# A change to a kernel

A Trainium2 kernel in Tile for eight cores. Each change is traced through the code before it is run; then its result is given, and at the end why.

## The inputs

From the reference program:

~~~python
kernel_name = 'mk_adj_ffn_d1_adj_r2_57984c'
~~~

The reference program's inputs, by name, type and shape, before any split over the cores:

~~~text
x: bfloat16 [4096, 128]
adj: bfloat16 [4096, 4096]
L0_gnn_kernel: bfloat16 [128, 128]
L0_gnn_bias: bfloat16 [128]
L0_gnn_beta: bfloat16 [4096]
L0_ffn_Wr: bfloat16 [128, 64]
L0_ffn_br: bfloat16 [64]
L0_ffn_W1: bfloat16 [64, 128, 256]
L0_ffn_b1: bfloat16 [64, 256]
L0_ffn_W2: bfloat16 [64, 256, 128]
L0_ffn_b2: bfloat16 [64, 128]
~~~

## The kernel

This version passes the check below.

~~~python
from concourse import mybir, bass
from concourse.libnrt import PhysicalAddress, get_dma_mask_from_physical, logical_to_physical_core_id
from concourse.masks import make_identity, make_upper_triangular
A = mybir.AluOpType
F = mybir.ActivationFunctionType
bf = mybir.dt.bfloat16
i32 = mybir.dt.int32
f32 = mybir.dt.float32
u32 = mybir.dt.uint32
C = 16
YW = 130
def input_shard_spec():
    rows = ("core_a", "core_b", "hbm")
    return {"x": (rows, None), "adj": (rows, None), "L0_gnn_beta": (rows,)}
def kernel(tc, ins, outs):
    nc = tc.nc
    out = outs[0]
    groups = [list(range(8))]
    with (
        tc.sbuf_pool(name="const", bufs=1) as cst,
        tc.sbuf_pool(name="work", bufs=1) as sb,
        tc.psum_pool(name="ps", bufs=1) as ps,
    ):
        gk = cst.tile([128, 128], bf, name="gk")
        x_lin = sb.tile([128, 4, 128], bf, name="x_lin")
        x_own = sb.tile([128, 4, 128], bf, name="x_own")
        adj = [sb.tile([128, 4096], bf, name=f"adj{t}") for t in range(2)]
        av = ins["adj"][0:256, :].rearrange("(p t) j -> p t j", t=2)
        def load_adj(q, t, h):
            q.dma_start(out=adj[t][:, h * 2048:(h + 1) * 2048], in_=av[:, t, h * 2048:(h + 1) * 2048])
        nc.scalar.dma_start(out=gk[:], in_=ins["L0_gnn_kernel"][:, :])
        nc.sync.dma_start(out=x_lin[:], in_=ins["x"].rearrange("(b p) f -> p b f", p=128))
        nc.scalar.preload_act_table_set("natural_log_exp_and_others")
        load_adj(nc.sync, 0, 0)
        nc.sync.dma_start(out=x_own[:].rearrange("p (h t) f -> p h t f", t=2), in_=ins["x"].rearrange("(h p t) f -> p h t f", h=2, t=2))
        beta_bf = cst.tile([128, 4], bf, name="beta_bf")
        nc.sync.dma_start(out=beta_bf[:].rearrange("p (h t) -> p h t", t=2), in_=ins["L0_gnn_beta"].rearrange("(h p t) -> p h t", h=2, t=2))
        wr_bf = cst.tile([128, 64], bf, name="wr_bf")
        nc.sync.dma_start(out=wr_bf[:], in_=ins["L0_ffn_Wr"][:, :])
        load_adj(nc.sync, 0, 1)
        nc.sync.dma_start(out=adj[1][:, 0:512], in_=av[:, 1, 0:512])
        gb = cst.tile([128, 128], bf, name="gb")
        def small_loads():
            nc.vector.memset(gb[0:1, 0:1], 0.0)
            nc.sync.dma_start(out=gb[:], in_=ins["L0_gnn_bias"][:].unsqueeze(0).to_broadcast([128, 128]))
            nc.sync.dma_start(out=br_bf[:], in_=ins["L0_ffn_br"][:].unsqueeze(0).to_broadcast([128, 64]))
            nc.sync.dma_start(out=b1r[:], in_=ins["L0_ffn_b1"][own8, :])
            nc.sync.dma_start(out=b2r[:], in_=ins["L0_ffn_b2"][own8, :])
        br_bf = cst.tile([128, 64], bf, name="br_bf")
        b1r = cst.tile([8, 256], bf, name="b1r")
        b2r = cst.tile([8, 128], bf, name="b2r")
        w1 = [cst.tile([128, n, 256], bf, name=f"w1{k}") for k, n in enumerate((2, 6))]
        w2 = cst.tile([128, 8, 2, 128], bf, name="w2")
        sp_pid = nc.sync.partition_id()
        own8 = bass.ds(sp_pid * 8, 8)
        act_pid = nc.scalar.partition_id()
        def load_w1():
            nc.scalar.dma_start(out=w1[0][:], in_=ins["L0_ffn_W1"][bass.ds(act_pid * 8, 2), :, :].rearrange("e d h -> d e h"))
        def load_w2():
            nc.gpsimd.memset(w1[1][0:1, 0, 0:1], 0.0)
            nc.gpsimd.memset(w2[0:1, 0, 0, 0:1], 0.0)
            nc.sync.dma_start(out=w1[1][:], in_=ins["L0_ffn_W1"][bass.ds(sp_pid * 8 + 2, 6), :, :].rearrange("e d h -> d e h"))
            nc.sync.dma_start(out=w2[:], in_=ins["L0_ffn_W2"][own8, :, :].rearrange("e (p k) f -> p e k f", k=2))
        tailb = ps.tile([128, 4, 128], f32, name="tailb")
        turn = [0]
        own_tail = []
        def tail(w=128, b=0):
            if b == 2:
                if not own_tail:
                    own_tail.append(ps.tile([128, 4, 128], f32, name="pt", bufs=3))
                t = own_tail[0]
            else:
                t = tailb
            turn[0] += 1
            return t[:, turn[0] % 4, 0:w]
        def bank():
            return ps.tile([128, 512], f32, name="acc", bufs=2)
        warm = cst.tile([128, 128], bf, name="warm")
        idb = cst.tile([128, 128], bf, name="idb")
        eps = cst.tile([128, 1], f32, name="eps")
        cen = cst.tile([128, 128], bf, name="cen")
        idf = cst.tile([128, 128], f32, name="idf")
        tri = cst.tile([128, 128], bf, name="tri")
        iota_e = cst.tile([128, 64], f32, name="iota_e")
        iota_e1 = cst.tile([1, 64], f32, name="iota_e1")
        iota_c = cst.tile([128, 8, C, 8], bf, name="iota_c")
        ysend = sb.tile([128, 4, YW], bf, name="ysend")
        yself = sb.tile([128, 4, YW], bf, name="yself")
        def spin(n):
            idle = bank()
            for i in range(n):
                nc.tensor.matmul(idle[:, 0:128], lhsT=warm[:], rhs=warm[:], start=True, stop=True)
        def constants():
            nc.vector.memset(warm[:], 0.0)
            make_identity(nc, idb[:])
            nc.vector.memset(eps[:], 1e-5)
            nc.vector.memset(one[:], 1.0)
            nc.vector.memset(ysend[:, :, 128:YW], 1.0)
            for h in range(2):
                nc.gpsimd.memset(ev[h][:], 0.0)
            nc.vector.memset(yself[:, :, 128:YW], 1.0)
            spin(16)
            nc.vector.tensor_scalar(cen[:], idb[:], -1.0 / 128, None, op0=A.add)
        def more_constants():
            nc.gpsimd.tensor_copy(idf[:], idb[:])
            make_upper_triangular(nc, tri[:])
            nc.gpsimd.iota(iota_c[:], [[0, 8], [1, C], [0, 8]], base=1, channel_multiplier=0, allow_small_or_imprecise_dtypes=True)
            nc.gpsimd.iota(iota_e1[:], [[1, 64]], base=1, channel_multiplier=0, allow_small_or_imprecise_dtypes=True)
            nc.gpsimd.iota(iota_e[:], [[1, 64]], base=0, channel_multiplier=0, allow_small_or_imprecise_dtypes=True)
        def rstd_of(out_ap, var_ap):
            nc.scalar.activation(out_ap, var_ap, F.Ln, bias=eps[:, 0:1])
            nc.scalar.activation(out_ap, out_ap, F.Exp, scale=-0.5)
        yall = sb.tile([128, 8, 4 * YW], bf, name="yall")
        mk = lambda n: [sb.tile([128, 8, 2, C, 8], bf, name=f"{n}{h}") for h in range(2)]
        rx, sx, ry, sy = mk("rx"), mk("sx"), mk("ry"), mk("sy")
        ob = [sb.tile([128, 2, 128], bf, name=f"ob{h}") for h in range(2)]
        ev = [sb.tile([128, 8, 256], bf, name=f"ev{h}") for h in range(2)]
        flat = lambda t: t[:].rearrange("p r t c e -> p r (t c e)")
        xb = sb.tile([128, 4, 128], f32, name="xb")
        mv = sb.tile([128, 12, 2], f32, name="mv")
        rs = sb.tile([128, 12], f32, name="rs")
        kh = cst.tile([128, 128], bf, name="kh")
        kl = cst.tile([128, 128], bf, name="kl")
        wrc = cst.tile([128, 64], f32, name="wrc")
        xT = sb.tile([128, 512], bf, name="xT")
        def times_k(dst, cols, scale):
            pks = [ps.tile([128, 512], f32, name=n, bufs=2)[:, 0:128] for n in ("mm", "mm", "acc", "acc")]
            for b, pk in enumerate(pks):
                nc.tensor.matmul(pk, lhsT=cols(b), rhs=kh[:], start=True, stop=False)
            for b in (0, 2, 1, 3):
                nc.tensor.matmul(pks[b], lhsT=cols(b), rhs=kl[:], start=False, stop=True)
            for b, pk in enumerate(pks):
                if b >= 2:
                    nc.scalar.activation(dst[:, b, 0:128], pk, F.Copy, scale=scale[:, b:b + 1])
                else:
                    nc.vector.tensor_scalar(dst[:, b, 0:128], pk, scale[:, b:b + 1], None, op0=A.mult)
        def four_stats(src, k):
            st = sb.tile([128, 4, 6], f32, name="st4", bufs=2)
            for b in range(4):
                nc.vector.bn_stats(st[:, b, :], src[:, b, :])
            for b in range(4):
                nc.vector.bn_aggr(mv[:, k + b, :], st[:, b, :])
        def own():
            pxT = ps.tile([128, 4, 128], bf, name="pt", bufs=3)
            pkc = tail()
            for b in range(4):
                nc.tensor.transpose(pxT[:, b, :], x_lin[:, b, :], idb[:])
            nc.tensor.matmul(pkc, lhsT=cen[:], rhs=gk[:], start=True, stop=True)
            nc.scalar.copy(xT[:], pxT[:].rearrange("p b q -> p (b q)"))
            st = sb.tile([128, 4, 6], f32, name="st4", bufs=2)
            for b in range(4):
                nc.vector.bn_stats(st[:, b, :], x_lin[:, b, :])
            nc.vector.tensor_copy(kh[:], pkc)
            for b in range(4):
                nc.vector.bn_aggr(mv[:, b, :], st[:, b, :])
            nc.vector.tensor_tensor(kl[:], pkc, kh[:], op=A.subtract)
            rstd_of(rs[:, 0:4], mv[:, 0:4, 1])
            times_k(ysend, lambda b: xT[:, b * 128:(b + 1) * 128], rs[:, 0:4])
        def own_self():
            four_stats(x_own, 8)
            rstd_of(rs[:, 8:12], mv[:, 8:12, 1])
            times_k(yself, lambda b: xT[:].rearrange("f (h p t) -> f h t p", h=2, t=2)[:, b // 2, b % 2, :], rs[:, 8:12])
        beta = cst.tile([128, 4], f32, name="beta")
        br = cst.tile([128, 64], f32, name="br")
        dbeta = cst.tile([128, 4, 128], bf, name="dbeta")
        def own_rest():
            pw = tail(64)
            nc.tensor.matmul(pw, lhsT=cen[:], rhs=wr_bf[:], start=True, stop=True)
            nc.vector.tensor_copy(beta[:], beta_bf[:])
            for b in range(4):
                nc.vector.tensor_scalar(dbeta[:, b, :], idb[:], beta[:, b:b + 1], None, op0=A.mult)
            nc.vector.tensor_copy(wrc[:], pw)
            for b in range(4):
                nc.vector.tensor_tensor(xb[:, b, :], x_own[:, b, :], gb[:], op=A.add)
            nc.vector.tensor_copy(br[:], br_bf[:])
        aT = [sb.tile([128, 32, 128], bf, name=f"aT{t}") for t in range(2)]
        aT1 = sb.tile([128, 32, 256], bf, name="aTh")
        def T(b, g, dve):
            pt = ps.tile([128, 8, 128], bf, name="pt", bufs=3)
            for k in range(8):
                n = g * 8 + k
                nc.tensor.transpose(pt[:, k, :], adj[b][:, n * 128:(n + 1) * 128], idb[:])
            if dve:
                nc.vector.tensor_copy(aT[b][:, g * 8:(g + 1) * 8, :], pt[:])
            else:
                nc.scalar.copy(aT[b][:, g * 8:(g + 1) * 8, :], pt[:])
        def transposed_load(g):
            nc.sync.dma_start_transpose(aT1[:, g * 8:(g + 1) * 8, :], ins["adj"][256:512, g * 1024:(g + 1) * 1024])
        x1 = sb.tile([128, 4, 128], f32, name="x1")
        zb = sb.tile([128, 4, 128], bf, name="zb")
        sc = sb.tile([128, 4], f32, name="sc")
        ms = sb.tile([128, 4], f32, name="ms")
        S = [sb.tile([128, 8, C, 8], bf, name=f"S{b}") for b in range(4)]
        SG = [sb.tile([128, 8, C, 8], bf, name=f"SG{b}") for b in range(4)]
        m8 = sb.tile([128, 4, 8], f32, name="m8")
        lg = sb.tile([128, 4, 64], f32, name="lg")
        oh = sb.tile([128, 4, 2, 64], bf, name="oh")
        gt = sb.tile([128, 4, 64], bf, name="gt")
        gt2 = sb.tile([128, 4, 2, 64], bf, name="gt2")
        g = sb.tile([128, 3, 4], f32, name="g")
        gg = sb.tile([128, 4, 2], f32, name="gg")
        i8 = sb.tile([128, 4, 8], u32, name="i8")
        idx = sb.tile([128, 4, 2], f32, name="idx")
        one = cst.tile([128, 1], f32, name="one")
        sel = sb.tile([128, 4, 64], bf, name="sel")
        posm = sb.tile([128, 4, 64], bf, name="posm")
        accs = {}
        def Q(b, q):
            if q == 0:
                accs[b] = bank()
            pa = accs[b][:, 0:129]
            for n in range(q * 8, q * 8 + 8):
                r, c = divmod(n, 4)
                w = aT[b][:, n, :] if b < 2 else aT1[:, n, :].rearrange("p (q t) -> p t q", t=2)[:, b - 2, :]
                nc.tensor.matmul(pa, lhsT=w, rhs=yall[:, r, c * YW:c * YW + 129], start=(n == 0), stop=False)
            if q == 3:
                nc.tensor.matmul(pa, lhsT=dbeta[:, b, :], rhs=yself[:, b, 0:129], start=False, stop=True)
        def s0a(b):
            s0r(b), s0x(b)
        def s0r(b):
            nc.vector.reciprocal(sc[:, b:b + 1], accs[b][:, 128:129])
        def s0x(b):
            pa = accs.pop(b)
            nc.vector.scalar_tensor_tensor(x1[:, b, :], pa[:, 0:128], sc[:, b:b + 1], xb[:, b, :], op0=A.mult, op1=A.add)
        sts = {}
        def s0b(b):
            sts[b] = sb.tile([128, 6], f32, name="st", bufs=4)
            nc.vector.bn_stats(sts[b][:], x1[:, b, :])
        def s0c(b):
            nc.vector.bn_aggr(mv[:, 4 + b, :], sts.pop(b)[:])
        def s0(b):
            s0a(b), s0b(b), s0c(b)
        def over_slots(ap):
            return ap.rearrange("p (r e) -> p r e", r=8).unsqueeze(2).to_broadcast([128, 8, C, 8])
        pls = {}
        def s1a(b):
            pz = tail(128, b)
            nc.tensor.transpose(pz, x1[:, b, :], idf[:])
            pls[b] = sb.tile([128, 128], f32, name="xT1", bufs=2)
            nc.scalar.copy(pls[b][:], pz)
        def s1b(b):
            k = 4 + b
            rstd_of(rs[:, k:k + 1], mv[:, k, 1:2])
        def zs(b):
            k = 4 + b
            nc.gpsimd.tensor_scalar(zb[:, b, :], x1[:, b, :], mv[:, k, 0:1], rs[:, k:k + 1], op0=A.subtract, op1=A.mult)
        def zshift(b):
            k = 4 + b
            nc.gpsimd.tensor_scalar(ms[:, b:b + 1], mv[:, k, 0:1], rs[:, k:k + 1], -1.0, op0=A.mult, op1=A.mult)
        def zs_act(b):
            k = 4 + b
            nc.scalar.activation(zb[:, b, :], x1[:, b, :], F.Identity, bias=ms[:, b:b + 1], scale=rs[:, k:k + 1])
        def s1(b):
            s1a(b), s1b(b), zs(b)
        def s2a(b):
            pl = tail(64, b)
            nc.tensor.matmul(pl, lhsT=pls.pop(b)[:], rhs=wrc[:], start=True, stop=True)
            pls[b] = pl
        def s2b(b):
            k = 4 + b
            nc.vector.scalar_tensor_tensor(lg[:, b, :], pls.pop(b), rs[:, k:k + 1], br[:], op0=A.mult, op1=A.add)
        def s2c(b):
            nc.vector.max(m8[:, b, :], lg[:, b, :])
        def s2d(b):
            nc.vector.tensor_scalar(sel[:, b, :], lg[:, b, :], m8[:, b, 1:2], None, op0=A.is_ge)
        def s2(b):
            s2a(b), s2b(b), s2c(b), s2d(b)
        def s3a(b):
            pr = tail(64, b)
            nc.tensor.matmul(pr, lhsT=tri[:], rhs=sel[:, b, :], start=True, stop=True)
            pls[b] = pr
        def s3b(b):
            nc.vector.tensor_tensor(posm[:, b, :], pls.pop(b), sel[:, b, :], op=A.mult)
        def s3c(b, rr=slice(0, 8)):
            nc.vector.tensor_tensor(S[b][:, rr], iota_c[:, rr], over_slots(posm[:, b, :])[:, rr], op=A.is_equal)
        def s3(b):
            s3a(b), s3b(b), s3c(b)
        def s4(b, on_dve=(False, False)):
            h, t = divmod(b, 2)
            for g in range(2):
                pd = bank() if b == 3 else ps.tile([128, 512], f32, name="mm", bufs=2)
                nc.tensor.matmul(pd[:], lhsT=zb[:, b, :],
                                 rhs=S[b][:, g * 4:(g + 1) * 4].rearrange("p r c e -> p (r c e)"), start=True, stop=True)
                d = sx[h][:, g * 4:(g + 1) * 4, t].rearrange("p r c e -> p r (c e)")
                if on_dve[g]:
                    nc.vector.tensor_copy(d, pd[:].rearrange("p (r f) -> p r f", r=4))
                else:
                    nc.scalar.copy(d, pd[:].rearrange("p (r f) -> p r f", r=4))
        G = [sb.tile([128, 8, 128], bf, name=f"G{b}") for b in range(4)]
        def pick(h, eng):
            bs = slice(2 * h, 2 * h + 2)
            for b in (2 * h, 2 * h + 1):
                nc.vector.max_index(i8[:, b, :], m8[:, b, :], lg[:, b, :])
            eng.tensor_copy(idx[:, bs], i8[:, bs, 0:2])
            eng.tensor_tensor(
                oh[:, bs].rearrange("p t k e -> p (t k) e"),
                iota_e[:].unsqueeze(1).to_broadcast([128, 4, 64]),
                idx[:, bs].rearrange("p t k -> p (t k)").unsqueeze(2).to_broadcast([128, 4, 64]),
                op=A.is_equal,
            )
            nc.vector.tensor_tensor(g[:, 0, bs], m8[:, bs, 1], m8[:, bs, 0], op=A.subtract)
        def gates(h):
            gate_lo(h), gate_ln(h), gate_hi(h)
        def gate_lo(h):
            bs = slice(2 * h, 2 * h + 2)
            nc.scalar.activation(g[:, 1, bs], g[:, 0, bs], F.Exp)
        def gate_ln(h):
            bs = slice(2 * h, 2 * h + 2)
            nc.scalar.activation(g[:, 2, bs], g[:, 1, bs], F.Ln, bias=one[:, 0:1])
        def gate_hi(h):
            bs = slice(2 * h, 2 * h + 2)
            nc.scalar.activation(gg[:, bs, 0], g[:, 2, bs], F.Exp, scale=-1.0)
            nc.gpsimd.tensor_tensor(gg[:, bs, 1], g[:, 1, bs], gg[:, bs, 0], op=A.mult)
            nc.gpsimd.tensor_tensor(
                gt2[:, bs].rearrange("p t k e -> p (t k) e"),
                oh[:, bs].rearrange("p t k e -> p (t k) e"),
                gg[:, bs].rearrange("p t k -> p (t k)").unsqueeze(2).to_broadcast([128, 4, 64]),
                op=A.mult,
            )
            nc.gpsimd.tensor_tensor(gt[:, bs], gt2[:, bs, 0, :], gt2[:, bs, 1, :], op=A.add)
        def gated(b, eng, rr=slice(0, 8)):
            eng.tensor_tensor(SG[b][:, rr], S[b][:, rr], over_slots(gt[:, b, :])[:, rr], op=A.mult)
        pgs = {}
        def gate_turned(b, rr=range(8)):
            if b not in pgs:
                pgs[b] = ps.tile([128, 8, 128], bf, name="tailb") if b in (0, 1, 3) else ps.tile([128, 8, 128], bf, name="pt", bufs=3)
            for r in rr:
                nc.tensor.transpose(pgs[b][:, r, :], SG[b][:, r].rearrange("p c e -> p (c e)"), idb[:])
        def gate_out(b, eng):
            pg = pgs.pop(b)
            if eng is nc.scalar:
                eng.copy(G[b][:], pg[:])
            else:
                eng.tensor_copy(G[b][:], pg[:])
        def prep_gate(b, eng):
            gate_turned(b), gate_out(b, eng)
        bT = cst.tile([128, 3, 8], f32, name="bT")
        def biases():
            pb = ps.tile([128, 3, 8], bf, name="pt", bufs=3)
            for k in range(2):
                nc.tensor.transpose(pb[:, k, :], b1r[:].rearrange("e (h k) -> e k h", k=2)[:, k, :], idb[0:8, 0:8])
            nc.tensor.transpose(pb[:, 2, :], b2r[:], idb[0:8, 0:8])
            nc.vector.tensor_copy(bT[:], pb[:])
        hTs = {}
        phs = {}
        def EA(h, e, act):
            EAm(h, e), EAe(h, e, act)
        def EAm(h, e):
            mvg = rx[h][:, :, :, :, e].rearrange("p r t c -> p (r t c)")
            ph = ps.tile([128, 2, 256], f32, name="pt", bufs=3)
            w1e = w1[e > 1][:, e - 2 * (e > 1), :].rearrange("p (m k) -> p k m", k=2)
            for k in range(2):
                nc.tensor.matmul(ph[:, k, :], lhsT=w1e[:, k, :], rhs=mvg, start=True, stop=True)
            phs[h, e] = ph
        def EAe(h, e, act):
            ph = phs.pop((h, e))
            hT = sb.tile([128, 2, 256], bf, name="hT", bufs=6)
            for k in range(2):
                if act:
                    nc.scalar.activation(hT[:, k, :], ph[:, k, :], F.Relu, bias=bT[:, k, e:e + 1])
                else:
                    nc.vector.tensor_scalar(hT[:, k, :], ph[:, k, :], bT[:, k, e:e + 1], 0.0, op0=A.add, op1=A.max)
            hTs[h, e] = hT
        def EB(h, e, act, beside=None):
            hT = hTs.pop((h, e))
            whole = bank() if e % 2 else ps.tile([128, 512], f32, name="mm", bufs=2)
            py, pf = whole[:, 0:256], whole[:, 256:257]
            for k in range(2):
                nc.tensor.matmul(py, lhsT=w2[:, e, k, :], rhs=hT[:, k, :], start=(k == 0), stop=(k == 1))
            if beside:
                beside(pf)
            d = sy[h][:, :, :, :, e].rearrange("p r t c -> p (r t c)")
            if not act:
                nc.vector.tensor_scalar(d, py, bT[:, 2, e:e + 1], None, op0=A.add)
            else:
                nc.scalar.activation(d, py, F.Identity, bias=bT[:, 2, e:e + 1])
            if beside is sum_tokens:
                nc.vector.tensor_copy(excess[:], pf)
            return pf
        ybs = {}
        def CT(b, split=True):
            h, t = divmod(b, 2)
            yb = sb.tile([128, 8, 128], bf, name="yb", bufs=2)
            parts = []
            for name, bufs, rr in (("pt", 3, range(0, 5)), ("mm", 2, range(5, 8))) if split else (("pt", 3, range(0, 8)),):
                py = ps.tile([128, len(rr), 128], bf, name=name, bufs=bufs)
                for j, r in enumerate(rr):
                    nc.tensor.transpose(py[:, j, :], ry[h][:, r, t].rearrange("p c e -> p (c e)"), idb[:])
                parts.append(py)
            ybs[b] = yb, parts
        def CE(b):
            yb, parts = ybs[b]
            if len(parts) == 1:
                nc.vector.tensor_copy(yb[:], parts[0][:])
            else:
                nc.vector.tensor_copy(yb[:, 0:5, :], parts[0][:])
                nc.scalar.copy(yb[:, 5:8, :], parts[1][:])
            ybs[b] = yb
        def set_flag(pf):
            nc.vector.tensor_scalar(flag[:], pf[0:1], 1.0, None, op0=A.min)
        pos = {}
        def CM(b):
            pos[b] = po = bank()[:, 0:128]
            yb = ybs.pop(b)
            for i, r in enumerate(range(8)):
                nc.tensor.matmul(po, lhsT=G[b][:, r, :], rhs=yb[:, r, :], start=(i == 0), stop=(i == 7))
        def CA(b):
            h, t = divmod(b, 2)
            nc.vector.tensor_tensor(ob[h][:, t, :], pos.pop(b), x1[:, b, :], op=A.add)
        cmax = sb.tile([1, 64], f32, name="cmax")
        ov = sb.tile([1, 64], f32, name="ov")
        past = sb.tile([128, 256], bf, name="past")
        excess = sb.tile([128, 1], f32, name="excess")
        flag = sb.tile([1, 1], i32, name="flag")
        cnt = sb.tile([1, 1], f32, name="cnt")
        nov = sb.tile([1, 1], i32, name="nov")
        def counts():
            pc = bank()[0:1, 0:256]
            nc.tensor.matmul(pc, lhsT=tri[:, 127:128], rhs=sel[:].rearrange("p b e -> p (b e)"), start=True, stop=True)
            return pc
        def find_overflow():
            nc.gpsimd.tensor_scalar(past[:], posm[:].rearrange("p b e -> p (b e)"), -float(C), 0.0, op0=A.add, op1=A.max)
        def sum_tokens(pf):
            for k in range(2):
                nc.tensor.matmul(pf, lhsT=past[:, k * 128:(k + 1) * 128], rhs=tri[:, 127:128], start=(k == 0), stop=(k == 1))
        def sum_all(pf):
            nc.tensor.matmul(pf[0:1], lhsT=excess[:], rhs=one[:], start=True, stop=True)
        def overflow(some):
            with tc.If(some > 0):
                nc.vector.tensor_reduce(cmax[:], counts().rearrange("p (b e) -> p e b", b=4), axis=mybir.AxisListType.X, op=A.max)
                nc.vector.scalar_tensor_tensor(ov[:], cmax[:], C + 0.5, iota_e1[:], op0=A.is_gt, op1=A.mult)
                nc.vector.tensor_scalar(cmax[:], cmax[:], C + 0.5, None, op0=A.is_gt)
                nc.vector.tensor_reduce(cnt[:], cmax[:], axis=mybir.AxisListType.X, op=A.add)
                nc.vector.tensor_copy(nov[:], cnt[:])
                n = nc.values_load(nov[:], min_val=0, max_val=64)
                gov = sb.tile([128, 4, 64], f32, name="gov")
                zT = sb.tile([128, 512], bf, name="zT")
                pz = ps.tile([128, 4, 128], bf, name="acc", bufs=2)
                for b in range(4):
                    nc.tensor.transpose(pz[:, b, :], zb[:, b, :], idb[:])
                nc.vector.tensor_copy(zT[:], pz[:].rearrange("p b q -> p (b q)"))
                nc.vector.scalar_tensor_tensor(gov[:], posm[:], C + 0.5, gt[:], op0=A.is_gt, op1=A.mult)
                with tc.For_i(0, n, 1):
                    top = sb.tile([1, 8], f32, name="top")
                    topb = sb.tile([1, 1], bf, name="topb")
                    at = sb.tile([1, 1], i32, name="at")
                    nc.vector.max(top[:], ov[:])
                    nc.vector.tensor_copy(topb[:], top[:, 0:1])
                    nc.vector.tensor_scalar(at[:], top[:, 0:1], -1.0, None, op0=A.add)
                    nc.vector.scalar_tensor_tensor(ov[:], ov[:], top[:, 0:1], ov[:], op0=A.is_lt, op1=A.mult)
                    e = nc.values_load(at[:], engines=[mybir.EngineType.SP], min_val=0, max_val=63)
                    u1 = sb.tile([128, 256], bf, name="u1")
                    u2 = sb.tile([128, 2, 128], bf, name="u2")
                    c1b = sb.tile([128, 2], bf, name="c1b")
                    c1 = sb.tile([128, 2], f32, name="c1")
                    c2 = sb.tile([128, 128], bf, name="c2")
                    nc.sync.dma_start(out=u1[:], in_=ins["L0_ffn_W1"][bass.ds(e, 1), :, :].rearrange("o d h -> d (o h)"))
                    nc.sync.dma_start(out=u2[:], in_=ins["L0_ffn_W2"][bass.ds(e, 1), :, :].rearrange("o (p k) f -> p (o k) f", k=2))
                    nc.sync.dma_start(out=c1b[:], in_=ins["L0_ffn_b1"][bass.ds(e, 1), :].rearrange("o (p k) -> p (o k)", k=2))
                    nc.sync.dma_start(out=c2[:], in_=ins["L0_ffn_b2"][bass.ds(e, 1), :].to_broadcast([128, 128]))
                    pe = bank()[:, 0:1]
                    col = sb.tile([128, 1], f32, name="col")
                    nc.tensor.matmul(pe, lhsT=tri[0:1, :], rhs=topb[:], start=True, stop=True)
                    nc.vector.tensor_scalar(col[:], pe, -1.0, None, op0=A.add)
                    one_e = sb.tile([128, 64], f32, name="one_e")
                    mine = sb.tile([128, 4, 64], f32, name="mine")
                    wt = sb.tile([128, 4], f32, name="wt")
                    nc.vector.tensor_scalar(one_e[:], iota_e[:], col[:, 0:1], None, op0=A.is_equal)
                    nc.vector.tensor_tensor(mine[:], gov[:], one_e[:].unsqueeze(1).to_broadcast([128, 4, 64]), op=A.mult)
                    nc.vector.tensor_reduce(wt[:], mine[:], axis=mybir.AxisListType.X, op=A.add)
                    nc.vector.tensor_copy(c1[:], c1b[:])
                    hO = sb.tile([128, 2, 512], bf, name="hO")
                    u1k = u1[:].rearrange("p (m k) -> p k m", k=2)
                    for k in range(2):
                        ph = bank()
                        nc.tensor.matmul(ph[:], lhsT=u1k[:, k, :], rhs=zT[:], start=True, stop=True)
                        nc.scalar.activation(hO[:, k, :], ph[:], F.Relu, bias=c1[:, k:k + 1])
                    py = ps.tile([128, 4, 128], f32, name="acc", bufs=2)
                    for b in range(4):
                        for k in range(2):
                            nc.tensor.matmul(py[:, b, :], lhsT=hO[:, k, b * 128:(b + 1) * 128], rhs=u2[:, k, :], start=(k == 0), stop=(k == 1))
                    yO = sb.tile([128, 4, 128], f32, name="yO")
                    nc.vector.tensor_tensor(yO[:], py[:], c2[:].unsqueeze(1).to_broadcast([128, 4, 128]), op=A.add)
                    for b in range(4):
                        nc.vector.scalar_tensor_tensor(x1[:, b, :], yO[:, b, :], wt[:, b:b + 1], x1[:, b, :], op0=A.mult, op1=A.add)
        E = mybir.EngineType
        D, ACT = False, True
        def gather(cc, dst, src, s):
            inc = cc.remote_dma_broadcast_einops(dst, src, remote_sem=cc.sems[s], repeat="R p f -> S p R f")
            cc.wait_inc(cc.sems[s], inc, acquire=[dst])
        def to_first(cc, dst, src, s):
            for arm in tc.SwitchCoreId([E.Pool], n=128):
                rank = arm.logical % 8
                chip = arm.logical - rank
                phys = [logical_to_physical_core_id(chip + r, arm.node_id_4) for r in range(8)]
                masks = [get_dma_mask_from_physical(p, phys[0]) for p in phys]
                pa = PhysicalAddress.from_phys(phys[0], node_id=arm.node_id_4)
                cc.remote_dma(dst[:, rank, :], src, remote_sem=cc.sems[s], pid=pa.pnc, routing_id=pa.rid, dma_engine_mask=masks[rank])
                if rank == 0:
                    cc.wait_inc(cc.sems[s], sum(m.bit_count() for m in masks), acquire=[dst])
        def a2a(cc, dst, src, s):
            inc = cc.remote_dma_broadcast_einops(flat(dst), flat(src), remote_sem=cc.sems[s], rearrange="R p S f -> S p R f")
            cc.wait_inc(cc.sems[s], inc, acquire=[flat(dst)])
        with tc.manual_schedule(engines={E.PE, E.DVE, E.Activation, E.Pool, E.SP}):
            with tc.collective(replica_groups=groups, shared_outs=[yall[:]], sems=1) as ca:
                constants()
                own()
                small_loads()
                gather(ca, yall[:], ysend[:].rearrange("p b f -> p (b f)"), 0)
            T(0, 0, True)
            own_self()
            nc.scalar.dma_start(out=adj[1][:, 512:2048], in_=av[:, 1, 512:2048])
            T(0, 1, False)
            T(0, 2, True), T(0, 3, False)
            load_w1()
            more_constants()
            own_rest()
            nc.sync.dma_start_transpose(aT[1][:, 16:32, :], av[:, 1, 2048:4096])
            for g4 in range(4):
                transposed_load(g4)
            spin(10)
            for q in range(4):
                Q(0, q)
            s0(0)
            T(1, 0, True)
            s1(0)
            T(1, 1, False)
            Q(1, 0)
            s2(0)
            Q(1, 2), Q(1, 1), Q(1, 3)
            s3a(0)
            Q(2, 0)
            s3b(0)
            s0(1)
            s1(1)
            s3c(0)
            Q(3, 0)
            s2a(1)
            s4(0, (False, False))
            s2b(1), s2c(1), s2d(1)
            Q(2, 1)
            s3(1)
            biases()
            Q(3, 1), Q(2, 2)
            pick(0, nc.vector)
            s4(1, (False, True))
            Q(3, 2)
            with tc.collective(
                replica_groups=groups,
                shared_outs=[flat(rx[0]), flat(rx[1]), flat(ry[0]), flat(ry[1]), ev[0][:], ev[1][:]],
                sems=6,
            ) as cc:
                a2a(cc, rx[0], sx[0], 0)
                load_w2()
                gates(0)
                lo, hi = slice(0, 4), slice(4, 8)
                Q(2, 3)
                s0a(2)
                Q(3, 3)
                s0r(3), s0b(2), s0x(3), s0c(2), s0b(3)
                s1a(2), s1b(2)
                s0c(3)
                gated(0, nc.gpsimd, lo)
                zs(2)
                s2a(2)
                s1a(3), s1b(3)
                zshift(3)
                gated(0, nc.gpsimd, hi)
                EA(0, 0, ACT)
                s2a(3)
                s2b(2), s2c(2), s2d(2), s2b(3)
                EAm(0, 1)
                s3a(2)
                s2c(3), s3b(2), s2d(3), s3c(2, lo)
                EAe(0, 1, ACT)
                zs_act(3)
                s3a(3)
                EA(0, 2, ACT)
                s3c(2, hi), s3b(3), s3c(3, lo), s3c(3, hi)
                s4(2, (False, True))
                EAm(0, 3)
                s4(3, (False, True))
                EAm(0, 4)
                gate_turned(0)
                gated(1, nc.gpsimd)
                a2a(cc, rx[1], sx[1], 1)
                for n in range(2, 14):
                    if n > 4:
                        EAm(n // 8, n % 8)
                    if n > 2:
                        EAe(n // 8, n % 8, n % 2 == 0)
                    if n == 3:
                        gate_out(0, nc.vector)
                    if n == 8:
                        gate_hi(1)
                        gated(2, nc.gpsimd)
                    if n == 13:
                        set_flag(pf)
                    if 2 < n < 13:
                        pf = EB((n - 3) // 8, (n - 3) % 8, n not in (3, 9, 11), {9: sum_tokens, 12: sum_all}.get(n))
                    if n == 3:
                        pick(1, nc.vector)
                        find_overflow()
                    if n == 6:
                        gate_lo(1)
                    if n == 7:
                        gate_ln(1)
                        gate_turned(1)
                    if n == 10:
                        a2a(cc, ry[0], sy[0], 2)
                        gated(3, nc.gpsimd)
                EA(1, 6, ACT)
                EB(1, 2, ACT)
                EA(1, 7, D)
                EB(1, 3, ACT)
                EB(1, 4, D)
                EB(1, 5, ACT)
                gate_turned(2, range(0, 4))
                EB(1, 6, D)
                EB(1, 7, ACT)
                a2a(cc, ry[1], sy[1], 3)
                CT(0, False)
                CT(1)
                overflow(nc.values_load(flag[:], min_val=0, max_val=1))
                CE(0)
                gate_out(1, nc.scalar)
                CE(1)
                gate_turned(2, range(4, 8))
                CM(0)
                gate_out(2, nc.scalar)
                prep_gate(3, nc.vector)
                CM(1)
                CA(0), CA(1)
                ovw = out.rearrange("(r h p t) f -> h p r (t f)", r=8, h=2, t=2)
                to_first(cc, ev[0][:], ob[0][:].rearrange("p b f -> p (b f)"), 4)
                with tc.If(sp_pid == 0):
                    nc.sync.dma_start(out=ovw[0], in_=ev[0][:])
                CT(2), CE(2)
                CT(3), CE(3)
                CM(2), CM(3)
                CA(2), CA(3)
                to_first(cc, ev[1][:], ob[1][:].rearrange("p b f -> p (b f)"), 5)
                with tc.If(sp_pid == 0):
                    nc.sync.dma_start(out=ovw[1], in_=ev[1][:])
~~~

## The check

Each version is built for the chip and then run in the instruction-level simulator with its race detector on. The run must end, and the outputs must be finite and agree with the reference within bounds. A version can fail by a data race, a semaphore race, a deadlock, NaN or inf, wrong values, a read of memory that it has not written, or a refusal by the build. The simulator fills memory that was never written with NaN and refuses most reads of bytes that still belong to an earlier tile. Tile gives a tile its slot at its first write; tiles of one tag take their slots in the order in which the code first writes them, while other ready work may be reordered; a deadlock over slots is found when the kernel is built. The race detector takes semaphore waits and drains, with what follows from them, as order. Queue order serves between TensorE's matmuls and transposes, except in the row-tile case below; on another engine it does not order a compute instruction's write after an earlier compute instruction's read, whatever the distance. It also counts as data races, when nothing orders them, two engines on one PSUM bank and 32-partition quadrant, reads included; two matmuls from different row tiles of one tiling mode into one bank and quadrant; and two Pool instructions in which different Q7 cores both read or both write the same 16 partitions, the cores being counted from each operand's start partition. A wait on an engine's compute instruction covers its earlier compute instructions. Most reads of SBUF or PSUM bytes last written under another tensor's name are refused, padding included.

## Change 1, to the kernel above

~~~diff
--- before.py
+++ after.py
@@ -287,18 +287,24 @@
                 else:
                     nc.scalar.copy(d, pd[:].rearrange("p (r f) -> p r f", r=4))
         G = [sb.tile([128, 8, 128], bf, name=f"G{b}") for b in range(4)]
-        def pick(h, eng):
+        def pick(h):
+            pick_idx(h), pick_f32(h), pick_hot(h)
+        def pick_idx(h):
             bs = slice(2 * h, 2 * h + 2)
             for b in (2 * h, 2 * h + 1):
                 nc.vector.max_index(i8[:, b, :], m8[:, b, :], lg[:, b, :])
-            eng.tensor_copy(idx[:, bs], i8[:, bs, 0:2])
-            eng.tensor_tensor(
+            nc.vector.tensor_tensor(g[:, 0, bs], m8[:, bs, 1], m8[:, bs, 0], op=A.subtract)
+        def pick_f32(h):
+            bs = slice(2 * h, 2 * h + 2)
+            nc.vector.tensor_copy(idx[:, bs], i8[:, bs, 0:2])
+        def pick_hot(h):
+            bs = slice(2 * h, 2 * h + 2)
+            nc.vector.tensor_tensor(
                 oh[:, bs].rearrange("p t k e -> p (t k) e"),
                 iota_e[:].unsqueeze(1).to_broadcast([128, 4, 64]),
                 idx[:, bs].rearrange("p t k -> p (t k)").unsqueeze(2).to_broadcast([128, 4, 64]),
                 op=A.is_equal,
             )
-            nc.vector.tensor_tensor(g[:, 0, bs], m8[:, bs, 1], m8[:, bs, 0], op=A.subtract)
         def gates(h):
             gate_lo(h), gate_ln(h), gate_hi(h)
         def gate_lo(h):
@@ -542,7 +548,7 @@
             s3(1)
             biases()
             Q(3, 1), Q(2, 2)
-            pick(0, nc.vector)
+            pick(0)
             s4(1, (False, True))
             Q(3, 2)
             with tc.collective(
@@ -591,21 +597,26 @@
                         EAe(n // 8, n % 8, n % 2 == 0)
                     if n == 3:
                         gate_out(0, nc.vector)
-                    if n == 8:
-                        gate_hi(1)
-                        gated(2, nc.gpsimd)
+                    if n == 5:
+                        pick_f32(1)
+                    if n == 7:
+                        pick_hot(1)
                     if n == 13:
                         set_flag(pf)
                     if 2 < n < 13:
                         pf = EB((n - 3) // 8, (n - 3) % 8, n not in (3, 9, 11), {9: sum_tokens, 12: sum_all}.get(n))
                     if n == 3:
-                        pick(1, nc.vector)
+                        pick_idx(1)
                         find_overflow()
+                    if n == 4:
+                        gate_lo(1)
+                    if n == 5:
+                        gate_ln(1)
                     if n == 6:
-                        gate_lo(1)
+                        gate_hi(1)
                     if n == 7:
-                        gate_ln(1)
                         gate_turned(1)
+                        gated(2, nc.gpsimd)
                     if n == 10:
                         a2a(cc, ry[0], sy[0], 2)
                         gated(3, nc.gpsimd)
~~~

### Trace

1. The diff, hunk by hunk.
- Hunk 1 splits `pick(h, eng)` into `pick_idx` (two `max_index` into `i8`, then the subtraction into `g[:, 0, bs]`), `pick_f32` (`i8` to `idx`) and `pick_hot` (`idx` and `iota_e` to `oh[:, bs]`). All are on `nc.vector`, and the shapes are kept.
- Hunk 2 turns `pick(0, nc.vector)` into `pick(0)`.
- Hunk 3 works inside `for n in range(2, 14)`. `gate_hi(1)` goes from n=8 to n=6, `gated(2, nc.gpsimd)` from n=8 to the end of n=7, `gate_lo(1)` from n=6 to n=4, and `gate_ln(1)` from n=7 to n=5. The old `pick(1, nc.vector)` at n=3 becomes `pick_idx(1)` at n=3, `pick_f32(1)` at n=5 and `pick_hot(1)` at n=7.
- No semaphore, pool tag, PSUM bank or tile allocation is added. The buffers concerned are `i8`, `idx`, `oh`, `g`, `gg`, `gt2`, `gt` and `SG[2]`.

2. Hunk 1 for h=0. `pick(0)` calls the three parts in a row. `pick_idx(0)` writes `i8[:, 0:2]` and `g[:, 0, 0:2]`. `pick_f32(0)` reads `i8[:, 0:2, 0:2]` and writes `idx[:, 0:2]`. `pick_hot(0)` reads that `idx` and writes `oh[:, 0:2]`. Only the subtraction moves ahead of the copy. It reads `m8[:, 0:2]`, written by `s2c(0)` and `s2c(1)` earlier. `gates(0)` follows inside the collective block and finds `g[:, 0, 0:2]` and `oh[:, 0:2]` written. For h=0 every byte has its writer first.

3. Operand legality. The old call passed `nc.vector` as `eng` at both call sites, so `nc.vector.tensor_copy(idx[:, bs], i8[:, bs, 0:2])` and the `is_equal` run on the same engine, with the same shapes and dtypes as before. All operands lie in SBUF and start at partition 0. The build meets no new operand form here.

4. Hunk 3, the loop by hand. The block is under `tc.manual_schedule` with PE, DVE, Activation, Pool and SP named, and dependencies are taken from accesses in the order traced. Calls of the changed family, trip by trip:
- n=2: none; only `n > 2` and `n > 4` arms exist, and neither holds.
- n=3: `gate_out(0, nc.vector)`, `EB(0, 0, ...)`, `pick_idx(1)`, `find_overflow()`.
- n=4: `EB(0, 1)`, `gate_lo(1)`.
- n=5: `pick_f32(1)`, `EB(0, 2)`, `gate_ln(1)`.
- n=6: `EB(0, 3)`, `gate_hi(1)`.
- n=7: `pick_hot(1)`, `EB(0, 4)`, `gate_turned(1)`, `gated(2, nc.gpsimd)`.
- n=10: the `ry[0]` exchange, then `gated(3, nc.gpsimd)`.
- n=13: `set_flag(pf)`, with `pf` from n=12.

5. The gate chain at n=3 to n=5. Is `g[:, 0, 2:4]` there for `gate_lo(1)`? `pick_idx(1)` at n=3 contains `nc.vector.tensor_tensor(g[:, 0, bs], m8[:, bs, 1], m8[:, bs, 0], op=A.subtract)`, one trip before the Exp. `gate_ln(1)` reads `g[:, 1, 2:4]`, written by `nc.scalar.activation(g[:, 1, bs], g[:, 0, bs], F.Exp)` at n=4. Both reads have writers of the same bytes before them, and Tile supplies the semaphores.

6. `pick_f32(1)` at n=5 reads `i8[:, 2:4, 0:2]`, written by the two `max_index` at n=3, for b=2 and b=3. The same-engine read after write is a case where the Trainium skill, on its VectorE page, says the drain does not make the data safe without a semaphore; Tile tracks this dependency and emits the wait. This part closes.

7. `gate_hi(1)` at n=6. It writes `gg[:, 2:4, 0]` from `g[:, 2, 2:4]`, ready since n=5, and `gg[:, 2:4, 1]` on Pool from `g[:, 1, 2:4]` and `gg[:, 2:4, 0]`. Its third instruction is:
`nc.gpsimd.tensor_tensor(gt2[:, bs]..., oh[:, bs].rearrange("p t k e -> p (t k) e"), gg[:, bs]..., op=A.mult)`.
Question: who has written `oh[:, 2:4]` by then? The only writer in the code is `pick_hot(h)` with `oh[:, bs].rearrange("p t k e -> p (t k) e")`. `pick_hot(0)` covers t = 0 and 1 only. `pick_hot(1)`, covering t = 2 and 3, stands under `if n == 7:`, a whole trip after `if n == 6: gate_hi(1)`.

8. Could another path fill those bytes? `oh = sb.tile([128, 4, 2, 64], bf, name="oh")` is one tile in a `bufs=1` pool; each partition holds 4·2·64·2 = 1024 bytes. h=0 covers bytes 0 to 511, h=1 bytes 512 to 1023. No memset names `oh`: `constants()` writes `warm`, `eps`, `one`, `ysend`, `yself`, `ev`, `idb` and `cen`. No loop encloses the code, so no earlier trip wrote the second half.

9. Could the schedule run `pick_hot(1)` first anyway? The two are on different engines, Pool and DVE, so queue order alone says nothing. The tracked dependency does: the read of `oh[:, 2:4]` is traced first and the write second, a write after read. Tile makes the DVE write wait for the Pool read. The order is thereby fixed in the wrong direction, on every schedule. It is not a data race, since a semaphore separates the pair. Nor is it a cycle: `gate_hi(1)` needs only `g`, `gg` and already-issued work, so it runs at once.

10. Effect of the read. Bytes 512 to 1023 of every partition of `oh` were never written in the program, so the simulator has them as NaN. The Pool product gives NaN in `gt2[:, 2:4]`, the add gives it in `gt[:, 2:4]`, and `gated(2, ...)` and `gated(3, ...)` would carry it to `SG`, `G` and the output rows of blocks 2 and 3. The first event is the read of unwritten bytes itself.

11. Remaining places. `gated(2, nc.gpsimd)` at n=7 reads `S[2]`, written by `s3c(2, lo)` and `s3c(2, hi)` before the loop, and `gt[:, 2, :]`, traced earlier on Pool. `gate_turned(2, range(0, 4))` comes after the loop, so `SG[2]` is written before it. `gate_turned(1)` uses the `tailb` tag in unchanged order. No PSUM bank changes owner and no semaphore count moves.

12. Weighing. One fault is certain: `gate_hi(1)` at n=6 consumes `oh[:, 2:4]` whose sole writer, `pick_hot(1)`, comes at n=7. It happens on every core and every schedule. NaN would be the consequence downstream, but the root and first event is the read of memory never written. The forecast is that failure.

Verdict before the run: it reads memory that it has not written, or goes out of bounds (chance of passing: 2 in 100).

### Result

The version read memory that it had not written, or went out of bounds.

~~~text
concourse.bass_interp.WorkerFailure: Worker process crashed during simulation: 1 (exit code 1), 2 (exit code 1), 3 (exit code 1), 4 (exit code 1), 5 (exit code 1), 6 (exit code 1), 7 (exit code 1), 8 (exit code 1)
Worker 1 raised RuntimeError: Attempt to read data for sbuf tensor oh_182 (id: 71) accessed memory that's uninitialized
(The other workers' errors are in this exception's `raised`, and on stderr.)
~~~

## Trying a fix

Step 7 found this fault: `oh_182` in worker 1's message is the tile `oh`, whose half `oh[:, 2:4]` `gate_hi(1)` reads at n=6, before `pick_hot(1)` at n=7. The repair must put that writer ahead, after `pick_f32(1)` at n=5; the top of n=6 does so.

~~~diff
--- before.py
+++ after.py
@@ -600,5 +600,5 @@
                     if n == 5:
                         pick_f32(1)
-                    if n == 7:
+                    if n == 6:
                         pick_hot(1)
                     if n == 13:
~~~

At n=6 `pick_hot(1)` now stands above `EB(0, 3)` and `gate_hi(1)`, so the Pool multiply becomes a tracked read after write on `oh[:, 2:4]`. Its own input `idx[:, 2:4]` comes from n=5. No tile, PSUM bank or semaphore total changes. The new DVE to Pool wait closes no cycle, since `pick_hot(1)` needs only `idx` and `iota_e`. A fault hidden later in the run is the small remaining risk. Chance of passing: 94 in 100.

The patched version passed the check.

The run confirms that with `pick_hot(1)` at n=6 the check passes; the patched version was not run on a chip. The patch cures the fault and adds no order beyond the needed read after write. It gives up one trip of the delay: the `is_equal` now stands ahead of `EAe(0, 7, D)` on DVE. Moving `gate_hi(1)` to n=7, between `pick_hot(1)` and `gated(2, nc.gpsimd)`, is another place to mend, untested.

## Why change 1 failed

Tile takes dependencies from accesses in traced order, as step 9 of the trace applies it, so a writer traced after its reader is held behind it and no schedule can repair the order. Before the change, `pick(1, nc.vector)` at n=3 wrote `oh` well ahead of `gate_hi(1)` at n=8.

A chip would be harmed too (not run): by the code, gates of blocks 2 and 3 would be multiplied from whatever bytes SBUF held.

The trace in hindsight. The forecast was right. Step 7 decided it, and step 8 ruled out any other writer: 4·2·64·2 = 1024 bytes per partition, the second half being 512 to 1023, recounts correctly. The result settles that the bytes were unwritten at the read, and the patched version, which changes only the trip of `pick_hot(1)`, passed. Four wordings are off, without effect on the forecast. Step 4 says that only `n > 2` and `n > 4` arms exist, but the loop also has `2 < n < 13` and the `n == ...` arms, none of which holds at n=2. Step 7's "a whole trip after" is less than a trip, since `pick_hot(1)` stands near the top of trip 7 and `gate_hi(1)` near the end of trip 6. Step 8's "No loop encloses the code" overlooks `for n in range(2, 14)`, but each of these calls for h=1 is made in one trip only. Step 10 says that bytes 512 to 1023 of `oh` were never written in the program, but `pick_hot(1)` writes them at n=7; they were only unwritten when `gate_hi(1)` read them.

To carry over. When one helper is split and its parts are spread over the trips of an unrolled loop, list each buffer's writer and reader by trip and by position inside the trip, because Tile takes dependencies from traced order and will not move a later-traced write ahead of an earlier read of the same bytes.
